# Moving the gate, the residual combine and the layer-norm statistics off VectorE in a hand-synchronised graph-attention kernel

A Trainium2 kernel in raw Bass, reviewed for correctness before it was run.

## The reference

~~~python
import numpy as np
import jax
import jax.numpy as jnp
def _softmax(x, axis=-1):
    return jax.nn.softmax(x, axis=axis)
def _gelu(x):
    return jax.nn.gelu(x, approximate=True)
def _silu(x):
    return jax.nn.silu(x)
def _sigmoid(x):
    return jax.nn.sigmoid(x)
def _layernorm(x, axis=-1, eps=1e-5):
    m = jnp.mean(x, axis=axis, keepdims=True)
    v = jnp.var(x, axis=axis, keepdims=True)
    return (x - m) / jnp.sqrt(v + eps)
def _scatter_add(tgt, idx, src, axis=0):
    return tgt.at[idx].add(src)
def _segment_sum(src, seg, n):
    return jax.ops.segment_sum(src, seg, n)
kernel_name = 'mk_adj_resnorm_d1_adj_128_1341cc'
def setup_inputs(seed: int = 0):
    np.random.seed(seed)
    _w = jnp.asarray
    def _rec_inputs():
        import jax
        import jax.numpy as jnp
        _gk = jax.random.key(seed)
        x = -0.000929 + 1 * jax.random.normal(jax.random.fold_in(_gk, 1), (8192, 128), jnp.float32)
        _a = jax.random.bernoulli(jax.random.fold_in(_gk, 2), 0.00390625, (8192, 8192))
        _a = jnp.logical_or(_a, jnp.swapaxes(_a, -1, -2))
        _a = jnp.logical_or(_a, jnp.eye(8192, dtype=bool))
        adj = _a.astype(jnp.int32)
        return x, adj
    x, adj = _rec_inputs()
    def _L0_gnn_setup():
        import jax, jax.numpy as jnp
        import numpy as np
        N = 8192
        IN = 128
        OUT = 128
        THR = 0.0001
        ALPHA = 0.2
        NEG = -1000000000.0
        key = jax.random.key(seed)
        k1, k2, k3, k4 = jax.random.split(key, 4)
        inp = jax.random.normal(k1, (N, IN), jnp.float32)
        W = jax.random.normal(k2, (IN, OUT), jnp.float32) * (1.414 * np.sqrt(2.0 / (IN + OUT)))
        a = jax.random.normal(k3, (2 * OUT, 1), jnp.float32) * (1.414 * np.sqrt(2.0 / (2 * OUT + 1)))
        adj = jax.random.randint(k4, (N, N), 0, 2, jnp.int32)
        return {'input': inp, 'W': W, 'a': a, 'adj': adj, 'M': N}
    _L0_gnn_all = _L0_gnn_setup()
    _L0_gnn_in = {k: v for k, v in _L0_gnn_all.items() if k in ('W', 'a', )}
    del _L0_gnn_all
    return {
        "x": x,
        "adj": adj,
        "L0_gnn_W": _L0_gnn_in["W"],
        "L0_gnn_a": _L0_gnn_in["a"],
    }
def reference(x, adj, L0_gnn_W, L0_gnn_a):
    import jax
    import jax.numpy as jnp
    def _L0_gnn_ref(input, W, a, adj, M):
        import jax, jax.numpy as jnp
        import numpy as np
        N = 8192
        IN = 128
        OUT = 128
        THR = 0.0001
        ALPHA = 0.2
        NEG = -1000000000.0
        h = input @ W
        a_src = a[:OUT, 0]
        a_dst = a[OUT:, 0]
        e = jax.nn.leaky_relu((h[:M] @ a_src)[:, None] + (h @ a_dst)[None, :], negative_slope=ALPHA)
        valid = (adj[:M] > 0) & (h.sum(axis=1) != 0)[None, :]
        att = jax.nn.softmax(jnp.where(valid, e, NEG), axis=1)
        att = jnp.where(valid, att, 0.0)
        L = valid.sum(axis=1).astype(h.dtype)
        top = att.max(axis=1)
        attention = jnp.where(att >= THR, att, 0.0) * L[:, None]
        attention = jnp.where((top > THR)[:, None], attention, 0.0)
        h_prime = attention @ h
        return jax.nn.elu(h[:M] + h_prime)
    x = _layernorm(x + _L0_gnn_ref(x, L0_gnn_W, L0_gnn_a, adj, 8192), axis=-1)
    return x
_drawn_inputs = setup_inputs
def setup_inputs(seed=0):
    import zlib
    import numpy as np
    out = dict(_drawn_inputs(seed))
    spreads = {}
    factors = {}
    for name, (base, spread) in spreads.items():
        noise = np.random.default_rng([zlib.crc32(name.encode()), seed]).standard_normal(out[name].shape)
        drawn = base * np.exp(spread * noise) if base else spread * noise
        out[name] = jnp.asarray(drawn.astype(out[name].dtype))
    for name, factor in factors.items():
        out[name] = (out[name] * factor).astype(out[name].dtype)
    return out
~~~

## The kernel before

This version passed the check below.

~~~python
import concourse.bass as bass
from concourse import mybir
from contextlib import ExitStack
def graph_attention_layer(nc, x, adj, W, a, q_dram, out):
    fp32, u8, i32 = mybir.dt.float32, mybir.dt.uint8, mybir.dt.int32
    ALU = mybir.AluOpType
    ACT = mybir.ActivationFunctionType
    AX = mybir.AxisListType
    N, F = x.shape
    P = 128
    F3 = F + 3
    NT = N // P
    CH = 2048
    NCH = N // CH
    GB = 8
    GC = GB * P
    NG = N // GC
    GPC = CH // GC
    NTR = 2
    AHEAD = 3
    NPT = 4
    XB = 4
    XC = XB * P
    NX = NT // XB
    NXB = 4
    ALPHA, THR, EPS = 0.2, 1e-4, 1e-5
    BIG = float(2 ** 60)
    x_tiles = x.rearrange("(t p) f -> t p f", p=P)
    x_steps = x.rearrange("(s t p) f -> s p t f", t=XB, p=P)
    q_flat = q_dram.rearrange("t p -> (t p)")
    adj_tiles = adj.rearrange("(t p) n -> t p n", p=P)
    out_tiles = out.rearrange("(t p) f -> t p f", p=P)
    ctx = ExitStack()
    with ctx:
        def sb(name, shape, dt=fp32):
            return ctx.enter_context(nc.sbuf_tensor(name, shape, dt))
        def sem(name):
            return ctx.enter_context(nc.semaphore(name))
        ident = sb("ident", [P, P])
        ones = sb("ones", [1, P])
        W_sb = sb("W_sb", [P, F3])
        WT_sb = sb("WT_sb", [P, P])
        a3 = sb("a3", [P, 3])
        h_sb = sb("h_sb", [P, NT, F3])
        s_col, d_col, sum_col = (h_sb[:, :, F + i:F + i + 1].rearrange("p t a -> p (t a)")
                                 for i in range(3))
        q_row = sb("q_row", [P, N])
        adj_sb = sb("adj_sb", [P, NCH, CH], i32)
        w_sb = sb("w_sb", [P, 2, CH])
        p_sb = sb("p_sb", [P, 2, N])
        pT = sb("pT", [P, NPT, GC])
        xT = pT[:, 0, :].rearrange("p (s c) -> p s c", s=2)
        x_in = p_sb[:, 1, 0:NXB * XC].rearrange("p (s t f) -> p s t f", s=NXB, t=XB)
        n_inv = sb("n_inv", [P, 2, NCH])
        d_max = sb("d_max", [P, 2])
        K_sb = sb("K_sb", [P, 2])
        q_col = sb("q_col", [P, NT])
        qT_sb = sb("qT_sb", [NT, P])
        r_bias = sb("r_bias", [P, NT])
        max_c = sb("max_c", [P, 2, NCH])
        row_max = sb("row_max", [P, 2])
        shift = sb("shift", [P, 2])
        sum_c = sb("sum_c", [P, 2, NCH])
        stats = sb("stats", [P, 2, 3])
        addends = sb("addends", [P, 2, 3, NCH])
        gate = sb("gate", [P, 2, 3])
        g_sb = sb("g_sb", [P, 2, F])
        neg = sb("neg", [P, 2, F])
        e_neg = sb("e_neg", [P, 2, F])
        x_res = sb("x_res", [P, 2, F])
        y_sb = sb("y_sb", [P, 2, F])
        elu = sb("elu", [P, 2, 2, F])
        moments = sb("moments", [P, 2, 6])
        consts = sb("consts", [P, 4])
        ln = sb("ln", [P, 2, 2])
        rs = sb("rs", [P, 2, 7])
        o_sb = sb("o_sb", [P, 2, F])
        tr_ps = [ctx.enter_context(nc.psum_tensor(f"tr_ps{i}", [P, GC], fp32)) for i in range(NTR)]
        acc_ps = [ctx.enter_context(nc.psum_tensor(f"acc_ps{i}", [P, 512], fp32)) for i in range(2)]
        h_ps = [ctx.enter_context(nc.psum_tensor(f"h_ps{i}", [P, 512], fp32)) for i in range(2)]
        xT_ps = [tr_ps[i][:, 0:512] for i in range(2)]
        hs_ps = [[h_ps[i][:, 0:2 * F3], tr_ps[i][:, 512:512 + 2 * F3]] for i in range(2)]
        k_ps = acc_ps[1]
        w_ps = acc_ps[0]
        passed = sem("passed")
        consts_zeroed = sem("consts_zeroed")
        consts_ready = sem("consts_ready")
        weights_loaded = sem("weights_loaded")
        WT_done = sem("WT_done")
        WT_copied = sem("WT_copied")
        Wa_done = sem("Wa_done")
        Wa_copied = sem("Wa_copied")
        x_loaded = [sem(f"x_loaded{i}") for i in range(NXB)]
        xT_done = sem("xT_done")
        xT_copied = sem("xT_copied")
        first_mm = sem("first_mm")
        h_copied = sem("h_copied")
        adj_loaded = [sem(f"adj_loaded{c}") for c in range(NCH)]
        adj_used = sem("adj_used")
        inv_ready = sem("inv_ready")
        masked_ready = sem("masked_ready")
        rowmax_ready = sem("rowmax_ready")
        dmax_done = sem("dmax_done")
        dmaxT_done = sem("dmaxT_done")
        dtop_done = sem("dtop_done")
        dtop_spread = sem("dtop_spread")
        K_ready = sem("K_ready")
        q_link = sem("q_link")
        qT_done = sem("qT_done")
        qT_copied = sem("qT_copied")
        q_stored = sem("q_stored")
        q_loaded = [sem(f"q_loaded{c}") for c in range(NCH)]
        bias_ready = sem("bias_ready")
        shift_ready = sem("shift_ready")
        relu_done = sem("relu_done")
        exp_done = sem("exp_done")
        stats_ready = sem("stats_ready")
        gate_link = sem("gate_link")
        gate_ready = sem("gate_ready")
        thr_done = sem("thr_done")
        tr_done = sem("tr_done")
        evac_done = sem("evac_done")
        mm_done = sem("mm_done")
        g_ready = sem("g_ready")
        neg_ready = sem("neg_ready")
        eneg_ready = sem("eneg_ready")
        xres_loaded = [sem(f"xres_loaded{i}") for i in range(2)]
        y_link = sem("y_link")
        y_ready = sem("y_ready")
        moments_ready = sem("moments_ready")
        var_ready = sem("var_ready")
        root_link = sem("root_link")
        rs_ready = sem("rs_ready")
        out_ready = sem("out_ready")
        out_stored = [sem(f"out_stored{i}") for i in range(2)]
        block = ctx.enter_context(nc.Block())
        def wait_apart(eng, *waits):
            for semaphore, value in waits:
                eng.wait_ge(semaphore, value)
            eng.sem_inc(passed, 1)
        def slots(eng, slot, last_lag, ahead=0, head=4):
            def straight(k):
                slot(k, k % 2, lambda lag: 0 <= k - lag < NT)
            for k in range(head):
                straight(k)
            with eng.Fori(head // 2, NT // 2 - ahead) as i:
                for u in range(2):
                    slot(i * 2 + u, u, lambda lag: True)
            for k in range(NT - 2 * ahead, NT + last_lag):
                straight(k)
        @block.sync
        def _(sp):
            sp.dma_start(W_sb[:, 0:F], W).then_inc(weights_loaded, 16)
            sp.dma_start(a3[:, 0:1], a[0:F, :]).then_inc(weights_loaded, 16)
            sp.dma_start(a3[:, 1:2], a[F:2 * F, :]).then_inc(weights_loaded, 16)
            for s in range(NXB):
                sp.dma_start(x_in[:, s, :, :], x_steps[s]).then_inc(x_loaded[s], 16)
            with sp.Fori(1, NX // NXB) as i:
                for b in range(NXB):
                    sp.wait_ge(xT_done, i * NXB + (b + 1 - NXB))
                    sp.dma_start(x_in[:, b, :, :], x_steps[bass.ds(i * NXB + b, 1)]
                                 .rearrange("s p t f -> p (s t) f")).then_inc(x_loaded[b], 16)
            for c in range(NCH):
                sp.dma_start(adj_sb[:, c, :], adj_tiles[0, :, c * CH:(c + 1) * CH])\
                  .then_inc(adj_loaded[c], 16)
            sp.wait_ge(qT_copied, 1)
            sp.dma_start(q_dram, qT_sb[:, :]).then_inc(q_stored, 16)
            sp.wait_ge(q_stored, 16)
            for c in range(NCH):
                sp.dma_start(q_row[:, c * CH:(c + 1) * CH],
                             q_flat[c * CH:(c + 1) * CH].partition_broadcast(P))\
                  .then_inc(q_loaded[c], 16)
            def slot(k, u, live):
                v = 1 - u
                for c in range(NCH):
                    if live(0) and not (isinstance(k, int) and k == 0):
                        sp.wait_ge(adj_used, k * NCH + (c + 1 - NCH))
                        sp.dma_start(adj_sb[:, c, :],
                                     adj_tiles[bass.ds(k, 1), :, c * CH:(c + 1) * CH]
                                     .rearrange("t p n -> (t p) n"))\
                          .then_inc(adj_loaded[c], 16)
                    if c == 0 and live(3):
                        if not isinstance(k, int) or k >= 5:
                            sp.wait_ge(y_ready, k - 4)
                        sp.dma_start(x_res[:, v, :], x_tiles[bass.ds(k - 3, 1)]
                                     .rearrange("t p f -> (t p) f")).then_inc(xres_loaded[v], 16)
                    if c == 1 and live(6):
                        sp.wait_ge(out_ready, k - 5)
                        sp.dma_start(out_tiles[bass.ds(k - 6, 1)].rearrange("t p f -> (t p) f"),
                                     o_sb[:, u, :]).then_inc(out_stored[u], 16)
            slots(sp, slot, 6, head=6)
            for u in range(2):
                sp.wait_ge(out_stored[u], 16 * (NT // 2))
        @block.gpsimd
        def _(pool):
            nc.gpsimd.memset(ident[:, :], 0.0).then_inc(consts_zeroed, 1)
            nc.gpsimd.memset(ones[:, :], 1.0).then_inc(consts_ready, 1)
            nc.gpsimd.memset(a3[:, 2:3], 1.0).then_inc(consts_ready, 1)
            for i, value in enumerate((EPS, -EPS / 2, 1.5, float(CH))):
                nc.gpsimd.memset(consts[:, i:i + 1], value).then_inc(consts_ready, 1)
            pool.wait_ge(consts_zeroed, 1)
            nc.gpsimd.affine_select(out=ident[:, :], in_=ident[:, :], compare_op=ALU.not_equal,
                                    fill=1.0, base=0, pattern=[[-1, P]], channel_multiplier=1)\
              .then_inc(consts_ready, 1)
            def slot(k, u, live):
                v = 1 - u
                if live(2):
                    wait_apart(pool, (g_ready, k - 1))
                    nc.gpsimd.tensor_scalar(neg[:, u, :], g_sb[:, u, :], 0.0, 0.0, ALU.min, ALU.add)\
                      .then_inc(neg_ready, 1)
                if live(3):
                    j = k - 3
                    nc.gpsimd.tensor_scalar(elu[:, v, 0, :], g_sb[:, v, :], 0.0, -1.0, ALU.max, ALU.add)\
                      .then_inc(y_link, 1)
                    pool.wait_ge(y_link, j * 2 + 1)
                    pool.wait_ge(eneg_ready, k - 2)
                    nc.gpsimd.tensor_tensor(elu[:, v, 1, :], elu[:, v, 0, :], e_neg[:, v, :], ALU.add)\
                      .then_inc(y_link, 1)
                    pool.wait_ge(y_link, j * 2 + 2)
                    if isinstance(k, int):
                        pool.wait_ge(xres_loaded[v], 16 * (j // 2 + 1))
                    else:
                        pool.wait_ge(xres_loaded[v], (j + (1 if u == 0 else 2)) * 8)
                    nc.gpsimd.tensor_tensor(y_sb[:, v, :], elu[:, v, 1, :], x_res[:, v, :], ALU.add)\
                      .then_inc(y_ready, 1)
                if live(4):
                    j = k - 4
                    if not isinstance(k, int):
                        wait_apart(pool, (rs_ready, k - 3), (out_stored[u], (j - u) * 8))
                    else:
                        pool.wait_ge(rs_ready, k - 3)
                        if j >= 2:
                            pool.wait_ge(out_stored[u], 16 * (j // 2))
                    nc.gpsimd.tensor_scalar(o_sb[:, u, :], y_sb[:, u, :], ln[:, u, 0:1], rs[:, u, 6:7],
                                            ALU.subtract, ALU.mult).then_inc(out_ready, 1)
            slots(pool, slot, 4, head=6)
        @block.scalar
        def _(act):
            nc.scalar.preload_act_table_set("natural_log_exp_and_others")
            act.wait_ge(consts_ready, 7)
            act.wait_ge(WT_done, 1)
            nc.scalar.copy(WT_sb[:, :], w_ps[:, 0:P]).then_inc(WT_copied, 1)
            act.wait_ge(Wa_done, 1)
            nc.scalar.copy(W_sb[:, F:F3], w_ps[:, 128:131]).then_inc(Wa_copied, 1)
            def first(s, u, peeled):
                act.wait_ge(xT_done, s + 1)
                if not peeled:
                    act.wait_ge(first_mm, s - 1)
                nc.scalar.copy(xT[:, u, :], xT_ps[u]).then_inc(xT_copied, 1)
            for s in range(2):
                first(s, s, True)
            with act.Fori(1, NX // 2) as i:
                for u in range(2):
                    first(i * 2 + u, u, False)
            def relu(k, u, c):
                nc.scalar.activation(p_sb[:, u, c * CH:(c + 1) * CH], q_row[:, c * CH:(c + 1) * CH],
                                     ACT.Relu, bias=r_bias[:, bass.ds(k, 1)],
                                     scale=-(1 - ALPHA) / ALPHA).then_inc(relu_done, 1)
            act.wait_ge(bias_ready, 1)
            for c in range(NCH):
                act.wait_ge(q_loaded[c], 16)
                relu(0, 0, c)
            def exp(k, u, c):
                pc = p_sb[:, u, c * CH:(c + 1) * CH]
                nc.scalar.activation(pc, pc, ACT.Exp, bias=shift[:, u:u + 1],
                                     accum_out=sum_c[:, u, c:c + 1]).then_inc(exp_done, 1)
            def evac(k, g):
                n = k * NG + g
                act.wait_ge(tr_done, n + 1)
                if not isinstance(n, int) or n >= NPT:
                    act.wait_ge(mm_done, n + (1 - NPT))
                nc.scalar.copy(pT[:, g % NPT, :], tr_ps[g % NTR][:, :]).then_inc(evac_done, 1)
            def root(u, to, values, function=ACT.Identity, **kw):
                nc.scalar.activation(rs[:, u, to:to + 1], values, function, **kw).then_inc(root_link, 1)
            def stat(u, to, values, **kw):
                nc.scalar.activation(addends[:, u, to, :], values, ACT.Identity,
                                     accum_out=stats[:, u, to:to + 1], **kw).then_inc(stats_ready, 1)
            def sums(k, u):
                act.wait_ge(exp_done, (k + 1) * NCH)
                stat(u, 0, sum_c[:, u, :])
                stat(u, 1, sum_c[:, u, :], scale=THR)
                stat(u, 2, n_inv[:, u, :], scale=-1.0, bias=consts[:, 3:4])
            def slot(k, u, live):
                v = 1 - u
                if live(0):
                    act.wait_ge(rowmax_ready, k + 1)
                    nc.scalar.mul(shift[:, u:u + 1], row_max[:, u:u + 1], -1.0).then_inc(shift_ready, 1)
                    act.wait_ge(shift_ready, k + 1)
                    exp(k, u, 0)
                last = isinstance(k, int) and k == NT - 1
                if last:
                    for c in range(1, NCH):
                        exp(k, u, c)
                    sums(k, u)
                if live(3):
                    act.wait_ge(neg_ready, k - 2)
                    nc.scalar.activation(e_neg[:, v, :], neg[:, v, :], ACT.Exp).then_inc(eneg_ready, 1)
                for c in range(NCH):
                    if live(0) and c + 1 < NCH and not last:
                        exp(k, u, c + 1)
                    if live(1):
                        for g in range(c * GPC, (c + 1) * GPC):
                            evac(k - 1, g)
                    if live(-1):
                        relu(k + 1, v, c)
                    if c == 1 and live(4):
                        act.wait_ge(var_ready, k - 3)
                        root(u, 0, ln[:, u, 1:2], bias=consts[:, 0:1])
                        root(u, 1, ln[:, u, 1:2], scale=-0.5, bias=consts[:, 1:2])
                    if c == 2 and live(4):
                        act.wait_ge(root_link, (k - 4) * 6 + 1)
                        root(u, 2, rs[:, u, 0:1], ACT.Ln)
                    if c == 3 and live(4):
                        act.wait_ge(root_link, (k - 4) * 6 + 3)
                        root(u, 3, rs[:, u, 2:3], ACT.Exp, scale=-0.5)
                if live(0) and not last:
                    sums(k, u)
                if live(4):
                    act.wait_ge(root_link, (k - 4) * 6 + 4)
                    root(u, 4, rs[:, u, 3:4], scale=rs[:, u, 3:4])
                    act.wait_ge(root_link, (k - 4) * 6 + 5)
                    root(u, 5, rs[:, u, 4:5], scale=rs[:, u, 1:2], bias=consts[:, 2:3])
                    act.wait_ge(root_link, (k - 3) * 6)
                    nc.scalar.activation(rs[:, u, 6:7], rs[:, u, 5:6], ACT.Identity,
                                         scale=rs[:, u, 3:4]).then_inc(rs_ready, 1)
            slots(act, slot, 4, ahead=1)
        @block.vector
        def _(dve):
            def first(s, u):
                dve.wait_ge(first_mm, s + 1)
                for half in range(2):
                    nc.vector.tensor_copy(h_sb[:, bass.ds(s * XB + half * 2, 2), :],
                                          hs_ps[u][half].rearrange("p (t f) -> p t f", t=2))\
                      .then_inc(h_copied, 1)
            with dve.Fori(0, NX // 2) as i:
                for u in range(2):
                    first(i * 2 + u, u)
            dve.wait_ge(h_copied, NX * 2)
            nc.vector.tensor_reduce(d_max[:, 0:1], d_col,
                                    AX.X, ALU.max).then_inc(dmax_done, 1)
            dve.wait_ge(dmaxT_done, 1)
            nc.vector.tensor_reduce(d_max[0:1, 1:2], k_ps[0:1, 0:P], AX.X, ALU.max).then_inc(dtop_done, 1)
            dve.wait_ge(dtop_spread, 1)
            nc.vector.tensor_scalar(K_sb[:, 0:1], k_ps[:, P:P + 1], ALPHA / BIG, None, ALU.mult)\
              .then_inc(K_ready, 1)
            nc.vector.tensor_scalar(K_sb[:, 1:2], k_ps[:, P:P + 1], (1 - ALPHA) / BIG, None, ALU.mult)\
              .then_inc(K_ready, 1)
            dve.wait_ge(K_ready, 2)
            nc.vector.tensor_scalar(q_col[:, :], d_col,
                                    -ALPHA / BIG, K_sb[:, 0:1], ALU.mult, ALU.add).then_inc(q_link, 1)
            dve.wait_ge(q_link, 1)
            nc.vector.scalar_tensor_tensor(out=q_col[:, :],
                                           in0=sum_col,
                                           scalar=0.0, in1=q_col[:, :],
                                           op0=ALU.is_equal, op1=ALU.max).then_inc(q_link, 1)
            nc.vector.tensor_scalar(r_bias[:, :], s_col,
                                    (1 - ALPHA) / BIG, K_sb[:, 1:2], ALU.mult, ALU.add)\
              .then_inc(bias_ready, 1)
            dve.wait_ge(qT_done, 1)
            nc.vector.tensor_copy(qT_sb[:, :], k_ps[0:NT, 2 * P:3 * P]).then_inc(qT_copied, 1)
            def slot(k, u, live):
                v = 1 - u
                def w_pass(c):
                    dve.wait_ge(adj_loaded[c], (k + 1) * 16)
                    if isinstance(k, int) and k == 0:
                        dve.wait_ge(q_loaded[c], 16)
                    if c >= 2:
                        wait_apart(dve, (masked_ready, k * NCH + (c - 1)))
                    nc.vector.scalar_tensor_tensor(
                        out=w_sb[:, c % 2, :], in0=adj_sb[:, c, :], scalar=0.0,
                        in1=q_row[:, c * CH:(c + 1) * CH], op0=ALU.is_le, op1=ALU.max,
                        accum_out=n_inv[:, u, c:c + 1]).then_inc(adj_used, 1)
                def logits(c):
                    cols = slice(c * CH, (c + 1) * CH)
                    wait_apart(dve, (adj_used, k * NCH + (c + 1)), (relu_done, k * NCH + (c + 1)))
                    nc.vector.tensor_tensor_reduce(
                        out=p_sb[:, u, cols], in0=p_sb[:, u, cols], in1=w_sb[:, c % 2, :],
                        scale=BIG, scalar=-4.0 * BIG, op0=ALU.subtract, op1=ALU.max,
                        accum_out=max_c[:, u, c:c + 1]).then_inc(masked_ready, 1)
                if live(0):
                    for c in range(0, NCH, 2):
                        w_pass(c)
                        w_pass(c + 1)
                        logits(c)
                        logits(c + 1)
                if live(4):
                    dve.wait_ge(y_ready, k - 3)
                    nc.vector.bn_stats(moments[:, u, :], y_sb[:, u, :]).then_inc(moments_ready, 1)
                if live(0):
                    dve.wait_ge(masked_ready, (k + 1) * NCH)
                    nc.vector.tensor_reduce(row_max[:, u:u + 1], max_c[:, u, :], AX.X, ALU.max)\
                      .then_inc(rowmax_ready, 1)
                if live(1):
                    dve.wait_ge(stats_ready, k * 3)
                    nc.vector.reciprocal(gate[:, v, 0:1], stats[:, v, 0:1]).then_inc(gate_link, 1)
                    for c in range(NCH):
                        pc = p_sb[:, v, c * CH:(c + 1) * CH]
                        nc.vector.scalar_tensor_tensor(out=pc, in0=pc, scalar=stats[:, v, 1:2], in1=pc,
                                                       op0=ALU.is_ge, op1=ALU.mult).then_inc(thr_done, 1)
                        if c == 0:
                            dve.wait_ge(gate_link, k * 2 - 1)
                            nc.vector.scalar_tensor_tensor(
                                out=gate[:, v, 1:2], in0=gate[:, v, 0:1], scalar=THR,
                                in1=stats[:, v, 2:3], op0=ALU.is_gt, op1=ALU.mult).then_inc(gate_link, 1)
                        if c == 1:
                            dve.wait_ge(gate_link, k * 2)
                            nc.vector.tensor_tensor(gate[:, v, 2:3], gate[:, v, 1:2], gate[:, v, 0:1],
                                                    ALU.mult).then_inc(gate_ready, 1)
                if live(4):
                    wait_apart(dve, (moments_ready, k - 3))
                    nc.vector.bn_aggr(ln[:, u, 0:2], moments[:, u, :]).then_inc(var_ready, 1)
                if live(2):
                    dve.wait_ge(mm_done, (k - 1) * NG)
                    dve.wait_ge(gate_ready, k - 1)
                    if not isinstance(k, int) or k >= 4:
                        dve.wait_ge(y_ready, k - 3)
                    nc.vector.scalar_tensor_tensor(
                        out=g_sb[:, u, :], in0=acc_ps[u][:, 0:F], scalar=gate[:, u, 2:3],
                        in1=h_sb[:, bass.ds(k - 2, 1), 0:F].rearrange("p a f -> p (a f)"),
                        op0=ALU.mult, op1=ALU.add).then_inc(g_ready, 1)
            slots(dve, slot, 4)
        @block.tensor
        def _(pe):
            pe.wait_ge(consts_ready, 7)
            pe.wait_ge(weights_loaded, 48)
            nc.tensor.transpose(w_ps[:, 0:P], W_sb[:, 0:F], ident[:, :]).then_inc(WT_done, 1)
            pe.wait_ge(WT_copied, 1)
            nc.tensor.matmul(w_ps[:, 128:131], WT_sb[:, :], a3[:, :], start=True, stop=True)\
              .then_inc(Wa_done, 1)
            pe.wait_ge(Wa_copied, 1)
            def first(s, b, loads):
                u = b % 2
                pe.wait_ge(x_loaded[b], loads * 16)
                if not isinstance(s, int) or s >= 2:
                    pe.wait_ge(xT_copied, s - 1)
                for t in range(XB):
                    last = nc.tensor.transpose(xT_ps[u][:, t * P:(t + 1) * P],
                                               x_in[:, b, t, :], ident[:, :])
                last.then_inc(xT_done, 1)
                if not isinstance(s, int) or s >= 1:
                    pe.wait_ge(xT_copied, s)
                    if not isinstance(s, int) or s >= 3:
                        pe.wait_ge(h_copied, (s - 2) * 2)
                    products_of_x(1 - u)
            def products_of_x(u):
                for t in range(XB):
                    last = nc.tensor.matmul(hs_ps[u][t // 2][:, (t % 2) * F3:(t % 2 + 1) * F3],
                                            xT[:, u, t * P:(t + 1) * P], W_sb[:, :],
                                            start=True, stop=True)
                last.then_inc(first_mm, 1)
            for s in range(NXB):
                first(s, s, 1)
            with pe.Fori(1, NX // NXB) as i:
                for b in range(NXB):
                    first(i * NXB + b, b, i + 1)
            pe.wait_ge(xT_copied, NX)
            pe.wait_ge(h_copied, (NX - 2) * 2)
            products_of_x((NX - 1) % 2)
            pe.wait_ge(dmax_done, 1)
            nc.tensor.transpose(k_ps[0:1, 0:P], d_max[:, 0:1], ident[:, :]).then_inc(dmaxT_done, 1)
            pe.wait_ge(dtop_done, 1)
            nc.tensor.matmul(k_ps[:, P:P + 1], ones[:, :], d_max[0:1, 1:2], start=True, stop=True)\
              .then_inc(dtop_spread, 1)
            pe.wait_ge(q_link, 2)
            nc.tensor.transpose(k_ps[0:NT, 2 * P:3 * P], q_col[:, :], ident[:, :]).then_inc(qT_done, 1)
            def tile(k, u, peeled):
                def transposes(g):
                    n = k * NG + g
                    if g % GPC == 0:
                        pe.wait_ge(thr_done, k * NCH + (g // GPC + 1))
                    if not peeled or n >= NTR:
                        pe.wait_ge(evac_done, n + (1 - NTR))
                    for b in range(GB):
                        at = g * GC + b * P
                        last = nc.tensor.transpose(tr_ps[g % NTR][:, b * P:(b + 1) * P],
                                                   p_sb[:, u, at:at + P], ident[:, :])
                    last.then_inc(tr_done, 1)
                def products(g):
                    pe.wait_ge(evac_done, k * NG + (g + 1))
                    if g == 0 and (not peeled or k >= 2):
                        pe.wait_ge(g_ready, k - 1)
                    for b in range(GB):
                        j = g * GB + b
                        last = nc.tensor.matmul(acc_ps[u][:, 0:F], pT[:, g % NPT, b * P:(b + 1) * P],
                                                h_sb[:, j, 0:F], start=(j == 0), stop=(j == NT - 1))
                    last.then_inc(mm_done, 1)
                for g in range(NG + AHEAD):
                    if g < NG:
                        transposes(g)
                    if g >= AHEAD:
                        products(g - AHEAD)
            for k in range(2):
                tile(k, k, True)
            with pe.Fori(1, NT // 2) as i:
                for u in range(2):
                    tile(i * 2 + u, u, False)
_INS = ["x", "adj", "L0_gnn_W", "L0_gnn_a"]
def kernel(**inputs):
    import numpy as _np
    import concourse.bacc as _bacc
    from concourse import mybir as _mybir
    from concourse.bass_utils import run_bass_kernel_spmd as _run
    nc = _bacc.Bacc("TRN2", target_bir_lowering=False, num_devices=1)
    arrays, args = {}, []
    for name in _INS:
        array = _np.ascontiguousarray(inputs[name])
        arrays[f"in_{name}"] = array
        args.append(nc.dram_tensor(f"in_{name}", array.shape, _mybir.dt.from_np(array.dtype),
                                   kind="ExternalInput").ap())
    shape = inputs["x"].shape
    q_dram = nc.dram_tensor("q_dram", (shape[0] // 128, 128), _mybir.dt.float32).ap()
    out = nc.dram_tensor("out_dram", shape, _mybir.dt.float32, kind="ExternalOutput").ap()
    graph_attention_layer(nc, *args, q_dram, out)
    r = _run(nc, [arrays], core_ids=[0])
    return r.results[0]["out_dram"]
~~~

## The change

The change unloads VectorE, which also does the masking and thresholding. Gate arithmetic and the `h` addition go to GpSimd. ScalarE evacuates and scales the accumulator into `hp_sb`, and computes the layer-norm mean and variance through `accum_out`. Thresholding now runs in two 4096-column passes instead of four of 2048, and VectorE's slot loop ends after one lagged slot.

~~~diff
--- before.py
+++ after.py
@@ -11,12 +11,15 @@
     F3 = F + 3
     NT = N // P
     CH = 2048
     NCH = N // CH
+    TC = 4096
+    NTC = N // TC
     GB = 8
     GC = GB * P
     NG = N // GC
     GPC = CH // GC
+    GPT = TC // GC
     NTR = 2
     AHEAD = 3
     NPT = 4
     XB = 4
@@ -63,18 +66,18 @@
         sum_c = sb("sum_c", [P, 2, NCH])
         stats = sb("stats", [P, 2, 3])
         addends = sb("addends", [P, 2, 3, NCH])
         gate = sb("gate", [P, 2, 3])
+        hp_sb = sb("hp_sb", [P, 2, F])
         g_sb = sb("g_sb", [P, 2, F])
         neg = sb("neg", [P, 2, F])
         e_neg = sb("e_neg", [P, 2, F])
         x_res = sb("x_res", [P, 2, F])
         y_sb = sb("y_sb", [P, 2, F])
         elu = sb("elu", [P, 2, 2, F])
-        moments = sb("moments", [P, 2, 6])
+        spread = sb("spread", [P, 2, 2, F])
         consts = sb("consts", [P, 4])
-        ln = sb("ln", [P, 2, 2])
-        rs = sb("rs", [P, 2, 7])
+        rs = sb("rs", [P, 2, 10])
         o_sb = sb("o_sb", [P, 2, F])
         tr_ps = [ctx.enter_context(nc.psum_tensor(f"tr_ps{i}", [P, GC], fp32)) for i in range(NTR)]
         acc_ps = [ctx.enter_context(nc.psum_tensor(f"acc_ps{i}", [P, 512], fp32)) for i in range(2)]
         h_ps = [ctx.enter_context(nc.psum_tensor(f"h_ps{i}", [P, 512], fp32)) for i in range(2)]
@@ -121,15 +124,15 @@
         tr_done = sem("tr_done")
         evac_done = sem("evac_done")
         mm_done = sem("mm_done")
         g_ready = sem("g_ready")
+        hp_ready = sem("hp_ready")
         neg_ready = sem("neg_ready")
+        recip_ready = sem("recip_ready")
         eneg_ready = sem("eneg_ready")
         xres_loaded = [sem(f"xres_loaded{i}") for i in range(2)]
         y_link = sem("y_link")
         y_ready = sem("y_ready")
-        moments_ready = sem("moments_ready")
-        var_ready = sem("var_ready")
         root_link = sem("root_link")
         rs_ready = sem("rs_ready")
         out_ready = sem("out_ready")
         out_stored = [sem(f"out_stored{i}") for i in range(2)]
@@ -203,9 +206,20 @@
                                     fill=1.0, base=0, pattern=[[-1, P]], channel_multiplier=1)\
               .then_inc(consts_ready, 1)
             def slot(k, u, live):
                 v = 1 - u
+                if live(1):
+                    wait_apart(pool, (recip_ready, k))
+                    nc.gpsimd.tensor_scalar(gate[:, v, 1:2], gate[:, v, 0:1], THR, stats[:, v, 2:3],
+                                            ALU.is_gt, ALU.mult).then_inc(gate_link, 1)
+                    pool.wait_ge(gate_link, k)
+                    nc.gpsimd.tensor_tensor(gate[:, v, 2:3], gate[:, v, 1:2], gate[:, v, 0:1],
+                                            ALU.mult).then_inc(gate_ready, 1)
                 if live(2):
+                    pool.wait_ge(hp_ready, k - 1)
+                    nc.gpsimd.tensor_tensor(g_sb[:, u, :], hp_sb[:, u, :],
+                                            h_sb[:, bass.ds(k - 2, 1), 0:F].rearrange("p a f -> p (a f)"),
+                                            ALU.add).then_inc(g_ready, 1)
                     wait_apart(pool, (g_ready, k - 1))
                     nc.gpsimd.tensor_scalar(neg[:, u, :], g_sb[:, u, :], 0.0, 0.0, ALU.min, ALU.add)\
                       .then_inc(neg_ready, 1)
                 if live(3):
@@ -230,10 +244,10 @@
                     else:
                         pool.wait_ge(rs_ready, k - 3)
                         if j >= 2:
                             pool.wait_ge(out_stored[u], 16 * (j // 2))
-                    nc.gpsimd.tensor_scalar(o_sb[:, u, :], y_sb[:, u, :], ln[:, u, 0:1], rs[:, u, 6:7],
-                                            ALU.subtract, ALU.mult).then_inc(out_ready, 1)
+                    nc.gpsimd.tensor_scalar(o_sb[:, u, :], y_sb[:, u, :], rs[:, u, 1:2], rs[:, u, 9:10],
+                                            ALU.add, ALU.mult).then_inc(out_ready, 1)
             slots(pool, slot, 4, head=6)
         @block.scalar
         def _(act):
             nc.scalar.preload_act_table_set("natural_log_exp_and_others")
@@ -302,28 +316,43 @@
                         for g in range(c * GPC, (c + 1) * GPC):
                             evac(k - 1, g)
                     if live(-1):
                         relu(k + 1, v, c)
+                    if c == 0 and live(2):
+                        act.wait_ge(mm_done, (k - 1) * NG)
+                        act.wait_ge(gate_ready, k - 1)
+                        nc.scalar.activation(hp_sb[:, u, :], acc_ps[u][:, 0:F], ACT.Identity,
+                                             scale=gate[:, u, 2:3]).then_inc(hp_ready, 1)
                     if c == 1 and live(4):
-                        act.wait_ge(var_ready, k - 3)
-                        root(u, 0, ln[:, u, 1:2], bias=consts[:, 0:1])
-                        root(u, 1, ln[:, u, 1:2], scale=-0.5, bias=consts[:, 1:2])
+                        act.wait_ge(y_ready, k - 3)
+                        nc.scalar.activation(spread[:, u, 0, :], y_sb[:, u, :], ACT.Identity,
+                                             accum_out=rs[:, u, 0:1]).then_inc(root_link, 1)
+                        act.wait_ge(root_link, (k - 4) * 9 + 1)
+                        root(u, 1, rs[:, u, 0:1], scale=-1.0 / F)
                     if c == 2 and live(4):
-                        act.wait_ge(root_link, (k - 4) * 6 + 1)
-                        root(u, 2, rs[:, u, 0:1], ACT.Ln)
+                        act.wait_ge(root_link, (k - 4) * 9 + 2)
+                        nc.scalar.activation(spread[:, u, 1, :], y_sb[:, u, :], ACT.Square,
+                                             bias=rs[:, u, 1:2], accum_out=rs[:, u, 2:3])\
+                          .then_inc(root_link, 1)
                     if c == 3 and live(4):
-                        act.wait_ge(root_link, (k - 4) * 6 + 3)
-                        root(u, 3, rs[:, u, 2:3], ACT.Exp, scale=-0.5)
+                        act.wait_ge(root_link, (k - 4) * 9 + 3)
+                        root(u, 3, rs[:, u, 2:3], scale=1.0 / F, bias=consts[:, 0:1])
+                        root(u, 4, rs[:, u, 2:3], scale=-0.5 / F, bias=consts[:, 1:2])
+                        act.wait_ge(root_link, (k - 4) * 9 + 4)
+                        root(u, 5, rs[:, u, 3:4], ACT.Ln)
+                if live(4):
+                    act.wait_ge(root_link, (k - 4) * 9 + 6)
+                    root(u, 6, rs[:, u, 5:6], ACT.Exp, scale=-0.5)
                 if live(0) and not last:
                     sums(k, u)
                 if live(4):
-                    act.wait_ge(root_link, (k - 4) * 6 + 4)
-                    root(u, 4, rs[:, u, 3:4], scale=rs[:, u, 3:4])
-                    act.wait_ge(root_link, (k - 4) * 6 + 5)
-                    root(u, 5, rs[:, u, 4:5], scale=rs[:, u, 1:2], bias=consts[:, 2:3])
-                    act.wait_ge(root_link, (k - 3) * 6)
-                    nc.scalar.activation(rs[:, u, 6:7], rs[:, u, 5:6], ACT.Identity,
-                                         scale=rs[:, u, 3:4]).then_inc(rs_ready, 1)
+                    act.wait_ge(root_link, (k - 4) * 9 + 7)
+                    root(u, 7, rs[:, u, 6:7], scale=rs[:, u, 6:7])
+                    act.wait_ge(root_link, (k - 4) * 9 + 8)
+                    root(u, 8, rs[:, u, 7:8], scale=rs[:, u, 4:5], bias=consts[:, 2:3])
+                    act.wait_ge(root_link, (k - 3) * 9)
+                    nc.scalar.activation(rs[:, u, 9:10], rs[:, u, 8:9], ACT.Identity,
+                                         scale=rs[:, u, 6:7]).then_inc(rs_ready, 1)
             slots(act, slot, 4, ahead=1)
         @block.vector
         def _(dve):
             def first(s, u):
@@ -382,44 +411,20 @@
                         w_pass(c)
                         w_pass(c + 1)
                         logits(c)
                         logits(c + 1)
-                if live(4):
-                    dve.wait_ge(y_ready, k - 3)
-                    nc.vector.bn_stats(moments[:, u, :], y_sb[:, u, :]).then_inc(moments_ready, 1)
                 if live(0):
                     dve.wait_ge(masked_ready, (k + 1) * NCH)
                     nc.vector.tensor_reduce(row_max[:, u:u + 1], max_c[:, u, :], AX.X, ALU.max)\
                       .then_inc(rowmax_ready, 1)
                 if live(1):
                     dve.wait_ge(stats_ready, k * 3)
-                    nc.vector.reciprocal(gate[:, v, 0:1], stats[:, v, 0:1]).then_inc(gate_link, 1)
-                    for c in range(NCH):
-                        pc = p_sb[:, v, c * CH:(c + 1) * CH]
+                    nc.vector.reciprocal(gate[:, v, 0:1], stats[:, v, 0:1]).then_inc(recip_ready, 1)
+                    for c in range(NTC):
+                        pc = p_sb[:, v, c * TC:(c + 1) * TC]
                         nc.vector.scalar_tensor_tensor(out=pc, in0=pc, scalar=stats[:, v, 1:2], in1=pc,
                                                        op0=ALU.is_ge, op1=ALU.mult).then_inc(thr_done, 1)
-                        if c == 0:
-                            dve.wait_ge(gate_link, k * 2 - 1)
-                            nc.vector.scalar_tensor_tensor(
-                                out=gate[:, v, 1:2], in0=gate[:, v, 0:1], scalar=THR,
-                                in1=stats[:, v, 2:3], op0=ALU.is_gt, op1=ALU.mult).then_inc(gate_link, 1)
-                        if c == 1:
-                            dve.wait_ge(gate_link, k * 2)
-                            nc.vector.tensor_tensor(gate[:, v, 2:3], gate[:, v, 1:2], gate[:, v, 0:1],
-                                                    ALU.mult).then_inc(gate_ready, 1)
-                if live(4):
-                    wait_apart(dve, (moments_ready, k - 3))
-                    nc.vector.bn_aggr(ln[:, u, 0:2], moments[:, u, :]).then_inc(var_ready, 1)
-                if live(2):
-                    dve.wait_ge(mm_done, (k - 1) * NG)
-                    dve.wait_ge(gate_ready, k - 1)
-                    if not isinstance(k, int) or k >= 4:
-                        dve.wait_ge(y_ready, k - 3)
-                    nc.vector.scalar_tensor_tensor(
-                        out=g_sb[:, u, :], in0=acc_ps[u][:, 0:F], scalar=gate[:, u, 2:3],
-                        in1=h_sb[:, bass.ds(k - 2, 1), 0:F].rearrange("p a f -> p (a f)"),
-                        op0=ALU.mult, op1=ALU.add).then_inc(g_ready, 1)
-            slots(dve, slot, 4)
+            slots(dve, slot, 1)
         @block.tensor
         def _(pe):
             pe.wait_ge(consts_ready, 7)
             pe.wait_ge(weights_loaded, 48)
@@ -465,10 +470,10 @@
             nc.tensor.transpose(k_ps[0:NT, 2 * P:3 * P], q_col[:, :], ident[:, :]).then_inc(qT_done, 1)
             def tile(k, u, peeled):
                 def transposes(g):
                     n = k * NG + g
-                    if g % GPC == 0:
-                        pe.wait_ge(thr_done, k * NCH + (g // GPC + 1))
+                    if g % GPT == 0:
+                        pe.wait_ge(thr_done, k * NTC + (g // GPT + 1))
                     if not peeled or n >= NTR:
                         pe.wait_ge(evac_done, n + (1 - NTR))
                     for b in range(GB):
                         at = g * GC + b * P
@@ -477,9 +482,9 @@
                     last.then_inc(tr_done, 1)
                 def products(g):
                     pe.wait_ge(evac_done, k * NG + (g + 1))
                     if g == 0 and (not peeled or k >= 2):
-                        pe.wait_ge(g_ready, k - 1)
+                        pe.wait_ge(hp_ready, k - 1)
                     for b in range(GB):
                         j = g * GB + b
                         last = nc.tensor.matmul(acc_ps[u][:, 0:F], pT[:, g % NPT, b * P:(b + 1) * P],
                                                 h_sb[:, j, 0:F], start=(j == 0), stop=(j == NT - 1))
~~~

## The check

The check is the build for the chip, then a run in the instruction-level simulator with its race detector on. The run must end, and the outputs must be finite and agree with the reference within bounds. The ways it can end:

A. it passes
B. a data race: two accesses to the same memory (SBUF, PSUM or DRAM) that nothing orders, a PSUM bank conflict among them
C. a semaphore race: a wait that different increments can meet, or an increment or clear that is not ordered with a wait and can change what the wait sees
D. deadlock or hang: instructions wait on each other for ever, whether the build finds the cycle, the simulator stops, or the run times out
E. NaN or inf turns up in an output or on the way
F. wrong values: finite, but they differ from the reference by more than the check allows
G. a read of memory that was never written or still holds another tile's data, or an access out of bounds
H. the build refuses the kernel: no space, an operand or instruction that the hardware rules do not allow, or a check of the builder such as low-precision accumulation
I. the chip stops the program with an error

## The review, before the run

**Counts.** `recip_ready`, `gate_link`, `gate_ready`, `hp_ready` and `g_ready` each rise once per row. The waits `k`, `k`, `k - 1`, `k - 1` and `k - 1` name the intended row. `thr_done` rises twice per row, and PE waits `k * NTC + (g // GPT + 1)` at g = 0 and 4. `root_link` rises nine times per row, and waits +1, +2, +3, +4, +6, +7, +8, +9 each cover the operand read next. Safe.

**Progress.** ACT slot k waits for row k-2's products, whose evacuations finished in ACT slot k-1. It also waits for row k-2's gate, from Pool slot k-1. That gate needs only DVE slot k-1 and a finished Pool slot k-2. Tails match: DVE ends at k = 64, while ACT and Pool end at 67. No cycle found.

**PSUM.** PE reuses `acc_ps[u]` only after `hp_ready, k - 1`, which is the ScalarE read of row k-2. The two accumulators are separate banks.

**Reuse of row buffers.**
- `hp_sb`: ACT first waits `neg_ready, k - 2`, which follows Pool's read for row k-4.
- `g_sb`, `neg` and `e_neg` are ordered through `y_link`, `eneg_ready` and `neg_ready`.
- `y_sb`: Pool waits `rs_ready` before the slot that overwrites it.
- `rs`: ACT waits `y_ready, k - 3`, later in Pool order than `o_sb` of row k-6.
- `h_sb`: VectorE's copies precede `recip_ready`.

**Numerics and space.** The centred sum of squares, Ln/Exp and one Newton step form a sound inverse root, and the sign of `rs[:, u, 1:2]` agrees with `ALU.add`. SBUF totals about 212,100 bytes per partition, about 212,300 with 32-byte padding. The SBUF page of the Trainium skill gives about 208 KiB usable (212,992), so it fits narrowly.

**`stats` and `gate` column 0: least trust.** Pool is a new reader of `stats[:, v, 2:3]` and `gate[:, v, 0:1]`. Each has two buffers, so row r+2 overwrites row r.

In ordinary slots, ACT's `act.wait_ge(gate_ready, k - 1)` sits at c == 0 and `sums(k, u)` comes at the end. That orders Pool's gate read of row k-2 before the new `stats`. It also orders it before DVE's next reciprocal, through `stats_ready`.

The last row differs. At k = 63, `if last:` runs the remaining exps and `sums(k, u)` before the c loop. ACT therefore writes `stats[:, 1, 2:3]` for row 63 before it waits for `gate_ready >= 62`, the row 61 gate. Pool reads that cell for row 61 in Pool slot 62.

Other possible orderings before `sums(63)`:
- ACT slot 62 waited only `gate_ready >= 61`, `neg_ready >= 60` and `y_ready >= 59`, all from Pool slot 61.
- `rowmax_ready >= 64` comes from DVE slot 63, and VectorE no longer waits on any Pool semaphore.
- DVE's `adj_loaded` for row 63 leads to SP slot 63, which waited `y_ready >= 59` and `out_ready >= 58`. That again reaches only the end of Pool slot 61.
- `neg_ready >= 61` in ACT slot 63 comes after the early `sums`.
- PE carries no later Pool dependency.

Pool slot 62's gate read is therefore unordered with the ACT write of `stats[:, 1, 2:3]`. It is likewise unordered with DVE slot 64's reciprocal into `gate[:, 1, 0:1]`. The old kernel was safe because VectorE made these reads itself, before the `rowmax_ready` that releases ACT.

In time the accesses lie most of a row apart, so values would probably be right. A detector that credits a wait only with the increments it requires should still report the pair. One that credits the semaphore's current value could miss it.

**Build.** The mixed immediate and pointer `tensor_scalar` with `is_gt` on GpSimd, and the register-indexed `h_sb` operand there, are new forms but look legal.

Chances: A 26, B 63, C 1, D 2, E 1, F 2, G 1, H 4, I 0.
Forecast: B.

## The result

The version failed with a data race.

~~~text
RaceCondition: Single-core race (core 0)
WRITE(stats) without proper synchronization with prior op READ(stats) which is Pool instruction #491, but this WRITE is only synchronized with Pool instructions through #490.
Prior Instruction I-380 :  PL TensorScalarPtr out=[dt.float32@gate_set+4:[[6, 128], [1, 1]]] in=[dt.float32@gate_set+3:[[6, 128], [1, 1]], 0.0001, dt.float32@stats_set+5:[[6, 128], [1, 1]]] op0=AluOpType.is_gt reverse0=False op1=AluOpType.mult reverse1=False apply_transpose=False is_tensor_scalar_addr=False is_scalar_tensor_tensor=False is_tensor_tensor_scan=False negate_second_output=False  update:S[gate_link]++1
Current Instruction I-998 : ACT Activation out=[dt.float32@addends_set+20:[[24, 128], [1, 4]], dt.float32@stats_set+5:[[6, 128], [1, 1]]] in=[dt.float32@n_inv_set+4:[[8, 128], [1, 4]], dt.float32@consts_set+3:[[4, 128], [1, 1]], -1, 0] func=ActivationFunctionType.Identity  update:S[stats_ready]++1
~~~

## The repair

A later version passed the same check. Against the failing version:

~~~diff
--- before.py
+++ after.py
@@ -305,6 +305,7 @@
                 if last:
                     for c in range(1, NCH):
                         exp(k, u, c)
+                    act.wait_ge(gate_ready, k - 1)
                     sums(k, u)
                 if live(3):
                     act.wait_ge(neg_ready, k - 2)
~~~

## Why

**The fault.** The change gave the gate arithmetic to GpSimd: `nc.gpsimd.tensor_scalar(gate[:, v, 1:2], gate[:, v, 0:1], THR, stats[:, v, 2:3],`. GpSimd thereby became a reader of `stats`, which ScalarE writes in `sums(k, u)`. The buffer has two halves, so row tile 63 overwrites the half of row tile 61.

In ordinary ScalarE slots, `act.wait_ge(gate_ready, k - 1)` at c == 0 comes before `sums` at the end of the slot, so the gate of row k-2 has been read. The slot with `last = isinstance(k, int) and k == NT - 1` is different. There the remaining exps and `sums(k, u)` run before the `for c in range(NCH):` loop that holds that wait.

**The addresses.** The report's write goes to `addends_set+20` and `stats_set+5`, which are `addends[:, 1, 2, :]` and `stats[:, 1, 2:3]`. It is the third `stat` of a `sums` with u = 1. The prior read takes `gate_set+3` and `stats_set+5`, so it is the Pool gate operation with v = 1, in an even slot. For row 61 that is Pool slot 62.

**What ScalarE knew.**
- Slot 63 first waits `rowmax_ready, k + 1`. This reaches back through VectorE's `adj_loaded` wait to SP slot 63.
- At c == 1, SP slot 63 waits `out_ready, k - 5`, which is 58. That is the `o_sb` write of row 57, the last compute instruction of Pool slot 61.
- ScalarE's own earlier waits, `gate_ready` 61, `neg_ready` 60 and `y_ready` 59, also end in Pool slot 61.

The next Pool compute instruction is the gate read of slot 62. This fits "only synchronized with Pool instructions through #490" against a read at #491.

**The count.** The printed Pool code has 8 setup instructions, then 0, 2, 4 and 7 in slots 0 to 3, and 8 in each of slots 4 to 61. That makes 485, so the slot 62 gate read is the 486th. The tool's number is five higher, and nothing printed explains the offset. The repair settles the trip instead, because its line runs only when k = 63.

**Why the old version was ordered.** VectorE read `stats[:, v, 2:3]` itself in slot 62. It reached the `rowmax_ready` of slot 63 only afterwards, and ScalarE waits for that.

**The repair.** The single added line, `act.wait_ge(gate_ready, k - 1)` under `if last:`, requires 62. The 62nd `gate_ready` increment is on the `tensor_tensor` that finishes row 61's gate. That instruction follows `pool.wait_ge(gate_link, k)`, so the `stats` read has completed. This is a true ordering edge, so it cures the race and does not merely quiet the checker.

The line also closes a second hazard. VectorE's slot 64 reciprocal rewrites `gate[:, 1, 0:1]` after `stats_ready` 192, which the early `sums` produces and which now follows the Pool read. No run reported this pair separately.

The wait forms no cycle. Pool slot 62's gate needs the reciprocal of VectorE slot 62 and the end of Pool slot 61. Both need ScalarE work only from slot 61 or earlier. The repair holds no unrelated lines.

The evidence does not settle whether the failing run had wrong values, since the checker stopped it first.

## On a chip

Nothing in the code would make the write wait for that read on a chip, and the Trainium skill's architecture overview calls unsynchronised concurrent access by independent engines a real hazard. If GpSimd fell far enough behind, row tile 61 would be gated with row tile 63's neighbour counts and could come out wrong without an error. The code puts most of a row's VectorE work between the two accesses, so harm looks unlikely in practice; no chip run is shown.

## The review in hindsight

The review forecast B and named the cell, the trip and both engines. The deciding step was to test the `gate_ready` order separately for the branch that moves `sums`: "ACT therefore writes `stats[:, 1, 2:3]` for row 63 before it waits for `gate_ready >= 62`". It then followed the other chains into ScalarE slot 63 and found that none before the write reaches past Pool slot 61. The tool's message agrees, with synchronisation stopping one instruction short of the read.

Its doubt lay in whether the detector would credit a wait with more than the increments it requires, which kept 26 on a pass. The run settled that for this pair: it was reported, although the code puts most of a row's VectorE work between the two accesses. The checks it listed as safe were not contradicted by the repaired version, which passed with one added wait.

## What to carry to other kernels

When a read moves to another engine, find again what releases the next writer of that double-buffered cell, because the reader's old program order may have been the only ordering. Repeat this for each peeled or special branch, since a branch that moves a write earlier can put it ahead of the wait that protects it in the common path. For the writing slot, list every wait before the write and trace each back to the last instruction of the reading engine that it proves finished; time between the accesses is no substitute.
